# A change to a kernel

A Trainium2 kernel in raw Bass. Each change is traced through the code before it is run; then its result is given, and at the end why.

## The inputs

From the reference program:

~~~python
kernel_name = 'mk_gnn_resnorm_d4_gnn_r16_92e58b'
~~~

The reference program's inputs, by name, type and shape:

~~~text
x: float32 [12500, 64]
src: int32 [400000]
dst: int32 [400000]
edge_type_2: int32 [400000]
edge_weight: float32 [400000]
edge_weight_n2: float32 [400000]
L0_gnn_relation_emb: float32 [2, 64]
L0_gnn_att_w: float32 [128, 1]
L0_gnn_att_b: float32 [1]
L0_gnn_W_w: float32 [64, 64]
L0_gnn_W_b: float32 [64]
L1_gnn_W: float32 [64, 64]
L1_gnn_b: float32 [64]
~~~

## The kernel

This version passes the check below. Parts that the changes do not touch are left out, as marked.

~~~python
import concourse.bass as bass
from concourse import mybir
from concourse.alu_op_type import AluOpType as ALU
from contextlib import ExitStack
F32, I32, I16, BF16 = mybir.dt.float32, mybir.dt.int32, mybir.dt.int16, mybir.dt.bfloat16
ACT = mybir.ActivationFunctionType
AX = mybir.AxisListType
ds = bass.ds
P = 128
N, F, E = 12500, 64, 400000
C = E // P
GC = 5
NG = C // GC
Q = 125
CQ = C // Q
HQ = CQ // GC
GE = GC * P
T = (N + P - 1) // P
NP = T * P
LAST = N - (T - 1) * P
BT_ = 7
NB = T // BT_
BN = BT_ * P
KEYS = 2 * NP
ROWS = KEYS + P
EPS = 1e-5
NTAB = 3
XW = F + 1
CD = 1350
NT = (C - CD) // GC
G0 = CD // GC
D = 5
DT = D * T
WD = 64
WC = 96
FAR = 65536.0
NOWHERE = 1048576.0
R = 6
OHR = 3
BR = 10
PSD = 3
FZ = 4
C0 = 1000
G00 = C0 // GC
NT0 = NG - G00
MSGS = 2
IDXS = 4
UZ = 5
PARTS = [(0, 200, (5,), 4), (200, 300, (3, 2), 4), (300, 500, (2, 2, 1), 4), (500, 700, (1, 1, 1, 1, 1), 3),
         (700, 1050, (1, 1, 1, 1, 1), 4), (1050, CD, (1, 1, 1, 1, 1), D)]
BLOCKS = [(g + sum(parts[:i]), k) for a, b, parts, _ in PARTS for g in range(a, b, GC) for i, k in enumerate(parts)]
NBLK = len(BLOCKS)
BLOCK_OF = [b for b, (_, k) in enumerate(BLOCKS) for _ in range(k)]
def rows_of(c):
    return next((d for _, b, _, d in PARTS if c < b), WD)
ROWS_OF = [rows_of(c) for c, _ in BLOCKS]
NB0 = BLOCK_OF[C0 - 1] + 1
def segments(blocks_n, width):
    first, base = [], None
    for b in range(blocks_n):
        at = N * (BLOCKS[b][0] / C) ** 2
        if base is None or at - base > width - D - 6:
            first.append(b)
            base = at
    return first + [blocks_n], [s for s, (a, z) in enumerate(zip(first, first[1:] + [blocks_n])) for _ in range(a, z)]
SEGS, SEG_OF = segments(NBLK, WC)
NSEG = len(SEGS) - 1
SEGS0, SEG_OF0 = segments(NB0, WD)
NS0 = len(SEGS0) - 1
def slots(seg_of, block_cost, zone_cost, zones_per, slots_n, first):
    blocks_n, segs_n = len(seg_of), seg_of[-1] + 1
    per = (sum(block_cost) + segs_n * zones_per * zone_cost) / (slots_n - 6 - first)
    blocks, zones = [0], [0]
    b = z = 0
    spent = 0.0
    for n in range(slots_n):
        due = per * (n + 1 - first)
        while spent < due and z < segs_n * zones_per and b and z < zones_per * (seg_of[b - 1] + 1) and \
                (b == blocks_n or seg_of[b] != seg_of[b - 1]) and b == blocks[-1]:
            z += 1
            spent += zone_cost
        while spent < due and b < blocks_n and (b == 0 or seg_of[b] == seg_of[b - 1] or
                                                (z == zones_per * seg_of[b] and b == blocks[-1])):
            b += 1
            spent += block_cost[b - 1]
        blocks.append(b)
        zones.append(z)
    assert b == blocks_n and z == segs_n * zones_per
    return blocks, zones
BLOCK_END, ZONE_END = slots(SEG_OF, [max(0.17 * k * d, 0.1 * k * d + 0.16 * d) for (_, k), d in zip(BLOCKS, ROWS_OF)],
                            25.0 / FZ, FZ, NT, 0)
NU = -(-T // 4)
BLOCK0_END, ZONE0_END = slots(SEG_OF0, [0.13 * k * d + 0.24 * d for (_, k), d in zip(BLOCKS[:NB0], ROWS_OF)],
                              11.0, NU // UZ, NT0, 8)
def gathered(l, n):
    per_layer = (NT - n % R + R - 1) // R
    return (l * per_layer + n // R + 1) * 16 * GC
def padded(n):
    return -(-n // 8) * 8
ND, ND0, NTT = padded(NBLK), padded(NB0), padded(NT)
NCB = CD - C0
XB_AT = [min(n for n in range(NT0) if BLOCK0_END[n + 1] > SEGS0[s_]) for s_ in range(NS0)]
def landed(n):
    return [16 * (1 + len(range(k, n, NTAB))) for k in range(NTAB)]
def xw_loads(n):
    return 16 * sum(GC if G00 + m < G0 else 1 for m in range(n % 2, n + 1, 2))
SLICES = [(0, 32), (32, 64), (64, 84), (84, T)]
ZONES = [(0, 25), (25, 50), (50, 74), (74, T)]
def program(nc, x, src, dst, edge_type_2, edge_weight, edge_weight_n2, rel, att_w, att_b, W0, b0, W1, b1, out):
    ctx = ExitStack()
    with ctx:
        def sb(name, shape, dt=F32):
            return ctx.enter_context(nc.sbuf_tensor(name, shape, dt))
        def sem(name):
            return ctx.enter_context(nc.semaphore(name))
        tables = [nc.dram_tensor(f"table{k}", (ROWS, F), F32, kind="Internal").ap() for k in range(NTAB)]
        xt = [nc.dram_tensor(f"xt{l}", (NP, F), F32, kind="Internal").ap() for l in range(3)]
        key_rows = nc.dram_tensor("key_rows", (NG, GE), I16, kind="Internal").ap()
        cmin_d = nc.dram_tensor("cmin_d", (1, C), I32, kind="Internal").ap()
        base_d = nc.dram_tensor("base_d", (1, C), F32, kind="Internal").ap()
        bad_d = nc.dram_tensor("bad_d", (E,), F32, kind="Internal").ap()
        nbad_d = nc.dram_tensor("nbad_d", (1, 4 * NG), I32, kind="Internal").ap()
        nq_d = nc.dram_tensor("nq_d", (1, Q), F32, kind="Internal").ap()
        w_d = nc.dram_tensor("w_d", (2, P, C), F32, kind="Internal").ap()
        src_i = sb("src_i", [P, C], I32)
        dst_l = sb("dst_l", [P, C])
        big = sb("big", [P, 2 * CQ * P + 2 * C])
        y = big[:, 0:2 * CQ * P]
        w1_c, w12_c = (big[:, 2 * CQ * P + k * C:2 * CQ * P + (k + 1) * C] for k in range(2))
        dinfo = sb("dinfo", [1, ND + ND0 + NTT + 32 + 32 + padded(NCB)], I16)
        xs = sb("xs", [P, T * XW])
        acc = sb("acc", [P, NP])
        arena = sb("arena", [P, 11700])
        key_f = arena[:, 0:C]
        same = arena[:, 3125:3765].bitcast(BF16)
        oh = arena[:, 3765:4085].bitcast(BF16)
# ... lines 137 to 149 left out
        GW = GC * XW
        gbuf = arena[:, 0:R * GW]
        OW = GC * WD
# ... lines 153 to 172 left out
        zero_c = sb("zero_c", [P, 1])
# ... lines 174 to 210 left out
        segb0, boff0 = (arena[0:1, rows0 + k * ND0:rows0 + k * ND0 + NB0] for k in range(2))
        gmin = arena[0:1, rows0 + 2 * ND0:rows0 + 2 * ND0 + NT]
        rows1 = rows0 + 2 * ND0 + NTT
        sbase, sbase0 = arena[0:1, rows1:rows1 + NSEG], arena[0:1, rows1 + 32:rows1 + 32 + NS0]
        nq_row = stat[0:1, 0:Q]
        offs_i, offs0_i, cols_i, bases_i, bases0_i, cbase_i = (
            dinfo[:, sum(m[:k]):sum(m[:k + 1])] for m in [(ND, ND0, NTT, 32, 32, padded(NCB))] for k in range(6))
        si = y[:, 0:CD].bitcast(I32)
        badr = r_src
        kd = dst_l[:, 0:CD]
        nslo = src_i[:, 0:CD].bitcast(F32)
        nkt = key_f[:, 0:C0]
        dense = big[:, 0:WC * T]
        w_l = w12_c
        win = big[:, 0:2 * WD * T]
        stage = [big[:, 2 * CQ * P + p * NTAB * BN:2 * CQ * P + (p + 1) * NTAB * BN] for p in range(2)]
        ps = ctx.enter_context(nc.psum_tensor("ps", [P, 4096], F32))
        BK = 512
        ps_bt = ps[0:WD, 0:GE]
        ps_m = ps[:, 2 * BK:2 * BK + GC * F]
        ps_pair = [ps[:, (3 + 2 * p) * BK:(5 + 2 * p) * BK] for p in range(2)]
        ps_tr0 = [ps[:, (3 + p) * BK:(4 + p) * BK] for p in range(2)]
        ps_s = [ps[:, (5 + p) * BK:(6 + p) * BK] for p in range(2)]
        ps_d = [ps[:, k * BK:k * BK + DT] for k in range(PSD)]
        ps_w = [ps[:, (3 + p) * BK:(3 + p) * BK + WD] for p in range(2)]
        ps_f = ps[:, 5 * BK:5 * BK + WC]
        ps_x = ps[:, 6 * BK:6 * BK + P]
        iota_p = ps[:, 7 * BK:7 * BK + DT]
        ps_T = ps[0:F, 0:BN]
        ps_B = [ps[:, (2 + p) * BK:(2 + p) * BK + BT_ * F] for p in range(2)]
# ... lines 241 to 271 left out
        flush_done, cleared, f_add = ([sem(f"{n}{l}") for l in range(3)] for n in ("flush_done", "cleared", "f_add"))
# ... lines 273 to 275 left out
        lo_step = sem("lo_step")
# ... lines 277 to 284 left out
        block = ctx.enter_context(nc.Block())
        def wait_alone(eng, sem_, value):
            eng.wait_ge(sem_, value)
            if not isinstance(value, int):
                eng.sem_inc(passed, 1)
        class Row:
            def __init__(self, eng, nm, row, most):
                self.eng, self.row, self.most = eng, row, most
                self.r = [eng.alloc_register(f"{nm}{k}") for k in range(8)]
            def value(self, i):
                if i % 8 == 0:
                    self.eng.load(self.r, self.row[:, i:i + 8])
                return self.eng.snap(self.r[i % 8], min_val=0, max_val=self.most)
        class Fix:
            def __init__(self, eng, nm):
                self.eng = eng
                self.r = [eng.alloc_register(f"{nm}{k}") for k in range(4)]
                self.n = eng.alloc_register(f"{nm}_n")
            def total(self):
                self.eng.load(self.r, tot_i[0:1, 0:4])
                return self.eng.snap(self.r[0], min_val=0, max_val=E)
            def group(self, g):
                self.eng.load(self.r, badg[:, ds(g * 4, 4)])
                return self.eng.snap(self.r[0], min_val=0, max_val=GE)
            def next(self):
                self.eng.reg_add(self.n, self.n, 1)
                return self.eng.snap(self.n, min_val=1, max_val=3 * C)
        x3 = xs[:, :].rearrange("p (j f) -> p j f", f=XW)
        def bc(ap, n, m):
            return ap.unsqueeze(2).to_broadcast([ap.shape[0], n, m])
        def columns(a):
            return a.rearrange("p (q t) -> p t q", t=CQ)
# ... lines 317 to 319 left out
        def ps_tr(b):
            return ps[:, (b % 4) * BK:(b % 4) * BK + 4 * Q].rearrange("p (t q) -> p t q", q=Q)
        def evacuated(b):
            return [(b + 1) // 2, b // 2]
        def evacuate(eng, copy, which, b0, b1):
            for b in range(b0, b1):
                if b % 2 == which:
                    a, t, n = batches[b]
                    eng.wait_ge(tr_done, b + 1)
                    copy(columns(lists[a][1][:, :])[:, t:t + n, :], ps_tr(b)[:, 0:n, :]).then_inc(ev[which], 1)
# ... lines 330 to 332 left out
            def rows(a):
                return a.rearrange("(q e) -> q e", q=Q)
# ... lines 335 to 547 left out
        def _(act):
# ... lines 549 to 557 left out
            def codes(i):
                if i >= BR // GC:
                    act.wait_ge(blk0_sum, BLOCK_OF[(i - BR // GC) * GC + GC - 1] + 1)
                r = i * GC % BR
                for k in range(GC):
                    ins = act.activation(lo0[:, (r + k) * 2 * P:(r + k + 1) * 2 * P], iota2[:, :], ACT.Abs,
                                         bias=nkt[:, i * GC + k:i * GC + k + 1])
                ins.then_inc(lo0_step, 1)
                act.wait_ge(lo0_step, i + 1)
                at = lo0[:, r * 2 * P:(r + GC) * 2 * P]
                act.activation(at, at, ACT.Relu, bias=1.0, scale=-1.0).then_inc(lo0_done, 1)
            def codes_up_to(i, added):
                while i < C0 // GC and (i < BR // GC or BLOCK_OF[(i - BR // GC) * GC + GC - 1] < added):
                    codes(i)
                    i += 1
                return i
            def turned(u):
                act.wait_ge(at_ps, u + 1)
                if u >= 2:
                    act.wait_ge(s_sum, u - 1)
                w = min(4, T - u % NU * 4) * P
                act.copy(at_sb[u % 2][:, 0:w], ps_tr0[u % 2][:, 0:w]).then_inc(at_done, 1)
            def zone_clear0(z):
                i = z % (NU // UZ) * UZ * 4
                at = win[:, i * P:min(i + UZ * 4, T) * P]
                act.copy(at, zero_c[:, :].to_broadcast([P, at.shape[1]])).then_inc(cleared0, 1)
            code = 0
            for n in range(NT0):
# ... lines 586 to 588 left out
                kw = rows_of((G00 + n) * GC)
                act.copy(bts[0:kw, :], ps_bt[0:kw, :]).then_inc(bts_done, 1)
                for z in range(ZONE0_END[n], ZONE0_END[n + 1]):
                    for u in range(z * UZ, (z + 1) * UZ):
# ... lines 593 to 604 left out
                o = n % MSGS * GC * F
                act.copy(msg[:, o:o + GC * F], ps_m).then_inc(msg_done, 1)
            for t in range(2):
                act.wait_ge(att_z, 1)
                act.activation(att[:, t * T:(t + 1) * T], zatt[:, :], ACT.Sigmoid,
                               bias=relc[:, t:t + 1]).then_inc(att_c, 1)
            for b in range(NB):
                act.wait_ge(zt_ps[0], b + 1)
                act.copy(zT[0], ps_T).then_inc(zt_sb[0], 1)
                act.wait_ge(hb_done, b + 1)
                act.activation(hb, hb, ACT.Tanh).then_inc(th_done, 1)
            def square(k, b):
                act.wait_ge(cen_done, k * NB + b + 1)
                if b >= 2:
                    act.wait_ge(var_done, k * NB + b - 1)
                act.activation(squares[k][b % 2], y[:, b * BT_ * F:(b + 1) * BT_ * F], ACT.Square).then_inc(sq_done, 1)
            def root(k):
                act.wait_ge(var_done, (k + 1) * NB)
                act.activation(stat[:, T:2 * T], stat[:, T:2 * T], ACT.Sqrt, bias=epsc[:, 0:1],
                               scale=1.0 / F).then_inc(sd_done, 1)
            for b in range(NB):
                square(0, b)
            root(0)
            def clear(s_, l):
                for z, (lo, hi) in enumerate(ZONES):
                    act.wait_ge(flush_done[l], s_ * FZ + z + 1)
                    act.copy(dense[:, lo * WC:hi * WC],
                             zero_c[:, :].to_broadcast([P, (hi - lo) * WC])).then_inc(cleared[l], 1)
            steps = 0
            for l in range(3):
                weight = [None, w_l, w_l][l]
                lo_l = los.bitcast(BF16) if l == 0 else los
                if l:
                    act.wait_ge(w_back, l * 16)
                cleared_s = 0
                for i in range(CD // GC):
                    while cleared_s < NSEG - 1 and i > -(-BLOCKS[SEGS[cleared_s + 1]][0] // GC):
                        clear(cleared_s, l)
                        cleared_s += 1
                    if i >= BR // GC:
                        act.wait_ge(blk_sum[l], BLOCK_OF[(i - BR // GC) * GC + GC - 1] + 1)
                    if i >= 1:
                        act.wait_ge(lo_done[l], i)
                    o = (i * GC % BR) * P
                    for k in range(GC):
                        ins = act.activation(lo_d[:, k * P:(k + 1) * P], iota_f[:, 0:P], ACT.Abs,
                                             bias=nslo[:, i * GC + k:i * GC + k + 1])
                    ins.then_inc(lo_step, 1)
                    steps += 1
                    act.wait_ge(lo_step, steps)
                    if weight is None:
                        act.activation(lo_l[:, o:o + GC * P], lo_d, ACT.Relu, bias=1.0,
                                       scale=-1.0).then_inc(lo_done[l], 1)
                        continue
                    act.activation(lo_d, lo_d, ACT.Relu, bias=1.0, scale=-1.0).then_inc(lo_step, 1)
                    steps += 1
                    act.wait_ge(lo_step, steps)
                    for k in range(GC):
                        ins = act.mul(lo_l[:, o + k * P:o + (k + 1) * P], lo_d[:, k * P:(k + 1) * P],
                                      weight[:, i * GC + k:i * GC + k + 1])
                    ins.then_inc(lo_done[l], 1)
                for s_ in range(cleared_s, NSEG):
                    clear(s_, l)
                for b in range(NB + 1):
                    if l == 0 and b < NB:
                        act.wait_ge(zt_ps[1], b + 1)
                        if b:
                            act.wait_ge(b_done[1], b)
                        act.copy(zT[1], ps_T).then_inc(zt_sb[1], 1)
                    if b:
                        square(l + 1, b - 1)
                root(l + 1)
        @block.tensor
        def _(pe):
            pe.wait_ge(const_done, 4)
            for b, (a, t, n) in enumerate(batches):
# ... lines 681 to 686 left out
                for k in range(n):
                    last = pe.transpose(ps_tr(b)[:, k, :], lists[a][0][:, (t + k) * P:(t + k + 1) * P],
                                        ident[0:Q, 0:Q])
                last.then_inc(tr_done, 1)
            pe.wait_ge(ld_c, 7 * 16)
            for k in range(2):
                last = pe.transpose(ps_O[0][0:F, k * F:(k + 1) * F], w_in[:, k * F:(k + 1) * F], ident[0:F, 0:F])
            last.then_inc(wt_ps, 1)
            pe.wait_ge(ev[0], evacuated(len(batches))[0])
            pe.wait_ge(ev[1], evacuated(len(batches))[1])
            pe.wait_ge(wt_done, 2)
            def block_sums0(b):
# ... lines 699 to 707 left out
                for k in range(parts):
                    r = (c + k) % BR
                    for t in range(2):
                        q = (r * 2 + t) * P
                        last = pe.matmul(ps_pair[b % 2][:, t * BK:t * BK + w], lo0[:, q:q + P],
                                         blk0[:, r * DT:r * DT + w], start=(k == 0), stop=(k == parts - 1),
                                         skip_group_check=True)
                last.then_inc(blk0_sum, 1)
            def turn(u):
                s_, i = u // NU, u % NU
                if i == 0:
                    pe.wait_ge(d0_add, SEGS0[s_ + 1])
                if u >= 2:
                    pe.wait_ge(at_done, u - 1)
                for k in range(min(4, T - 4 * i)):
                    last = pe.transpose(ps_tr0[u % 2][:, k * P:(k + 1) * P], win_x[:, 4 * i + k, :], ident[:, :])
                last.then_inc(at_ps, 1)
            def key_sums(u):
                s_, i = u // NU, u % NU
                pe.wait_ge(at_done, u + 1)
                if i == 0:
                    pe.wait_ge(xb_in[s_ % 2], (s_ // 2 + 1) * 32)
                if u >= 2:
                    pe.wait_ge(s_add, u - 1)
                for k in range(min(4, T - 4 * i)):
                    last = pe.matmul(ps_s[u % 2][:, k * P:(k + 1) * P], at_sb[u % 2][:, k * P:(k + 1) * P], xb[s_ % 2],
                                     start=True, stop=True)
                last.then_inc(s_sum, 1)
# ... lines 736 to 763 left out
            with pe.If(fix.total() > 0):
                pe.wait_ge(f0_row, 16)
                pe.reg_mov(fix.n, 0)
                with pe.Fori(0, NG) as g:
                    with pe.If(fix.group(g) > 0):
                        with pe.Fori(0, GC):
                            wait_alone(pe, f0_same, fix.next())
                            pe.matmul(ps_x[:, 0:F], fsame, frow, start=True, stop=True).then_inc(f0_mm, 1)
                    pe.sem_inc(passed, 1)
            pe.sem_inc(passed, 1)
            pe.wait_ge(wt_done, 3)
            def zpath(l, b, wT, to):
                wait_alone(pe, z_done[l], b + 1)
                for k in range(BT_):
                    last = pe.transpose(ps_T[:, k * P:(k + 1) * P], zb[:, k * F:(k + 1) * F], ident[:, :])
                last.then_inc(zt_ps[l], 1)
                pe.wait_ge(zt_sb[l], b + 1)
                for k in range(BT_):
                    last = pe.matmul(to[:, k * F:(k + 1) * F], zT[l][:, k * P:(k + 1) * P], wT,
                                     start=True, stop=True)
                last.then_inc(b_done[l], 1)
            for b in range(NB):
                zpath(0, b, w0T[:, :], ps_B[0])
            pe.reg_mov(fix.n, 0)
            def fixup(l, M):
                with pe.If(fix.total() > 0):
# ... lines 790 to 792 left out
                    with pe.Fori(0, NG) as g:
                        with pe.If(fix.group(g) > 0):
                            with pe.Fori(0, GC):
                                n = fix.next()
                                with pe.Fori(0, T) as j:
                                    wait_alone(pe, fix_one, pe.snap(n * T + j + 1, min_val=1, max_val=3 * C * T + T))
                                    pe.matmul(ps_x[0:M, :], gbuf[:, 0:M], fix_oh, start=True,
                                              stop=True).then_inc(fix_mm, 1)
                        pe.sem_inc(passed, 1)
                pe.sem_inc(passed, 1)
            for l in range(3):
                M = F + 1 if l == 0 else F
                lo_l = los.bitcast(BF16) if l == 0 else los
                blk_l = blk.bitcast(BF16) if l == 0 else blk
                def block_sums(b, l=l, lo_l=lo_l, blk_l=blk_l):
                    c, parts = BLOCKS[b]
                    pe.wait_ge(lo_done[l], c // GC + 1)
                    pe.wait_ge(blk_done[l], b + 1)
                    if b >= PSD:
                        pe.wait_ge(d_add[l], b - PSD + 1)
                    w = ROWS_OF[b] * T
                    for k in range(parts):
                        r = (c + k) % BR
                        last = pe.matmul(ps_d[b % PSD][:, 0:w], lo_l[:, r * P:(r + 1) * P], blk_l[:, r * DT:r * DT + w],
                                         start=(k == 0), stop=(k == parts - 1))
                    last.then_inc(blk_sum[l], 1)
                dv = dense.rearrange("p (s d) -> p s d", s=T)
                def flush_zone(zi, l=l, M=M, dv=dv):
                    s_, z = zi // FZ, zi % FZ
                    if z == 0:
                        pe.wait_ge(d_add[l], SEGS[s_ + 1])
                        if s_:
                            pe.wait_ge(f_add[l], s_)
                    for t in range(*ZONES[z]):
                        last = pe.matmul(ps_f[0:M, :], xs[:, t * XW:t * XW + M], dv[:, t, :], start=(t == 0),
                                         stop=(t == T - 1), skip_group_check=True)
                    last.then_inc(flush_done[l], 1)
                for n in range(NT):
                    for zi in range(ZONE_END[n], ZONE_END[n + 1]):
                        flush_zone(zi)
                    for b in range(BLOCK_END[n], BLOCK_END[n + 1]):
                        block_sums(b)
                    pe.wait_ge(gath[n % R], gathered(l, n))
                    pe.wait_ge(oh_done[l], n + 1)
                    if n >= 2:
                        pe.wait_ge(acc_add[l], n - 1)
                    for k in range(GC):
                        o = (n % R) * GW + k * XW
                        q = (n % OHR) * OW + k * WD
                        last = pe.matmul(ps_w[n % 2][0:M, :], gbuf[:, o:o + M], ohr[:, q:q + WD], start=(k == 0),
                                         stop=(k == GC - 1), skip_group_check=True)
                    last.then_inc(agg_done[l], 1)
                fixup(l, M)
                rhs = w1T[:, :] if l == 0 else ident[0:F, 0:F]
                pe.wait_ge(main_end[l], 1)
                def sums_out(b, l=l, M=M, rhs=rhs):
                    if b >= 2:
                        pe.wait_ge(o_used[l], b - 1)
                    for k in range(BT_):
                        t = b * BT_ + k
                        last = pe.matmul(ps_O[b % 2][:, k * M:(k + 1) * M], acc[0:M, t * P:(t + 1) * P], rhs,
                                         start=True, stop=True)
                    last.then_inc(o_done[l], 1)
                for b in range(NB + 1):
                    if b < NB:
                        sums_out(b)
                    if l == 0 and b:
# ... lines 860 to 863 left out
                        for k in range(BT_):
                            last = pe.transpose(ps_T[:, k * P:(k + 1) * P], own[c % 2][:, k * F:(k + 1) * F],
                                                ident[:, :])
                        last.then_inc(zt_ps[1], 1)
                        pe.wait_ge(zt_sb[1], c + 1)
                        if c >= 2:
                            pe.wait_ge(yl_done, c - 1)
                        for k in range(BT_):
                            last = pe.matmul(ps_B[c % 2][:, k * F:(k + 1) * F], zT[1][:, k * P:(k + 1) * P],
                                             w1T[0:F, 0:F], start=True, stop=True)
                        last.then_inc(b_done[1], 1)
        @block.vector
        def _(dve):
            v = dve
            links = [0]
            def link(ins):
                links[0] += 1
                ins.then_inc(dch, 1)
                v.wait_ge(dch, links[0])
# ... lines 883 to 891 left out
            def per_block(rows, c_view, each):
                b0 = 0
                for c0, c1, parts, _ in PARTS:
                    m = (c1 - c0) // GC
                    r3 = rows[:, b0:b0 + m * len(parts)].rearrange("o (g i) -> o g i", i=len(parts))
                    c3 = c_view[:, c0:c1].rearrange("o (g k) -> o g k", k=GC)
                    for i, k in enumerate(parts):
                        o = sum(parts[:i])
                        each(r3[:, :, i], c3[:, :, o:o + k], m, k)
                    b0 += m * len(parts)
            def least(row, cols, m, k):
                if k == 1:
                    v.tensor_copy(row, cols[:, :, 0])
                else:
                    v.tensor_reduce(row, cols, AX.X, ALU.min)
            def spread_row(row, cols, m, k):
                if k == 1:
                    v.tensor_copy(cols[:, :, 0], row)
                else:
                    v.tensor_copy(cols, bc(row, m, k))
            def spread_bases(row, to, bases, segs):
                for s_ in range(len(segs) - 1):
                    ins = v.tensor_copy(bases[:, s_:s_ + 1], row[:, segs[s_]:segs[s_] + 1])
                link(ins)
                link(v.tensor_scalar(bases, bases, float(N - (WC if segs is SEGS else WD)), None, ALU.min))
                for s_ in range(len(segs) - 1):
                    ins = v.tensor_copy(to[:, segs[s_]:segs[s_ + 1]],
                                        bases[:, s_:s_ + 1].to_broadcast([1, segs[s_ + 1] - segs[s_]]))
                link(ins)
# ... lines 921 to 1000 left out
            def row(ap, m):
                return ap.unsqueeze(1).to_broadcast([P, m, F])
            def dense_codes():
                link(v.tensor_copy(si[:, 0:C0], nkt))
                link(v.tensor_single_scalar(si[:, 0:C0], si[:, 0:C0], 2 * P - 1, ALU.bitwise_and))
                link(v.tensor_single_scalar(nkt, si[:, 0:C0], -1.0, ALU.mult))
                v.sem_inc(codes_done, 1)
            def dense_keys(lo, hi, room):
                rows = rows_of(lo)
                far, tmp = room[:, 0:hi - lo], room[:, hi - lo:2 * (hi - lo)].bitcast(I32)
                at = kd[:, lo:hi]
                link(v.tensor_single_scalar(far, at, 0.0, ALU.is_lt))
                link(v.scalar_tensor_tensor(far, at, float(rows), far, ALU.is_ge, ALU.max))
                link(v.scalar_tensor_tensor(at, far, NOWHERE, at, ALU.mult, ALU.add))
                link(v.tensor_single_scalar(tmp, src_i[:, lo:hi], P.bit_length() - 1, ALU.arith_shift_right))
                link(v.scalar_tensor_tensor(at, tmp, float(rows), at, ALU.mult, ALU.add))
                link(v.tensor_single_scalar(tmp, src_i[:, lo:hi], P - 1, ALU.bitwise_and))
                link(v.tensor_single_scalar(nslo[:, lo:hi], tmp, -1.0, ALU.mult))
            def dense_runs(lo, hi, most):
                cuts = sorted({lo, hi} | {c for _, c, _, _ in PARTS if lo < c < hi})
                return [(c, min(c + most, z)) for a, z in zip(cuts, cuts[1:]) for c in range(a, z, most)]
            def bad_marks():
                link(v.tensor_single_scalar(badr, r_dst, 0.0, ALU.is_lt))
                link(v.scalar_tensor_tensor(badr, r_dst, wlim[:, 0:1], badr, ALU.is_ge, ALU.max))
                v.sem_inc(bad_done, 1)
            def bad_counts():
                link(v.tensor_reduce(nb_q[:, :], badr.rearrange("q (h e) -> q h e", h=HQ), AX.X, ALU.add))
                v.tensor_reduce(nq[:, :], nb_q[:, :], AX.X, ALU.add)
                link(v.tensor_copy(nb_i[:, :].rearrange("q (h w) -> q h w", w=4)[:, :, 0], nb_q[:, :]))
                v.sem_inc(nb_done, 1)
            def bad_total():
                v.wait_ge(nq_l, 16)
                link(v.tensor_reduce(fdst[0:1, :], nq_row, AX.X, ALU.add))
                v.tensor_copy(tot_i[:, :], fdst[0:1, :].to_broadcast([1, 4])).then_inc(tot_done, 1)
            def scores():
                v.wait_ge(ld_c, 7 * 16)
                v.wait_ge(ld_x, 32)
                link(v.tensor_tensor(yv, xv, row(attw[:, 0:F], T), ALU.mult))
                v.tensor_reduce(zatt[:, :], yv, AX.X, ALU.add)
                link(v.tensor_tensor(relb[:, :].rearrange("p (t f) -> p t f", f=F),
                                     relb[:, :].rearrange("p (t f) -> p t f", f=F), row(attw[:, F:2 * F], 2), ALU.mult))
                link(v.tensor_reduce(relc[:, :], relb[:, :].rearrange("p (t f) -> p t f", f=F), AX.X, ALU.add))
                link(v.tensor_scalar(relc[:, :], relc[:, :], attb[:, 0:1], None, ALU.add))
                v.sem_inc(att_z, 1)
            def block_hots0(b):
                c, parts = BLOCKS[b]
                if c + parts > BR:
                    v.wait_ge(blk0_sum, BLOCK_OF[c + parts - 1 - BR] + 1)
                w = ROWS_OF[b] * T
                for k in range(parts):
                    r = (c + k) % BR
                    ins = v.tensor_scalar(blk0[:, r * DT:r * DT + w], iota_p[:, 0:w], kd[:, c + k:c + k + 1], None,
                                          ALU.is_equal)
                ins.then_inc(blk0_done, 1)
            def hots0_up_to(b, added):
                while b < NB0 and (BLOCKS[b][0] + BLOCKS[b][1] <= BR or
                                   BLOCK_OF[BLOCKS[b][0] + BLOCKS[b][1] - 1 - BR] < added):
                    block_hots0(b)
                    b += 1
                return b
            offs0 = Row(v, "dve_z", offs0_i, WD - D)
            win_t = win.rearrange("p (s t d) -> p t s d", s=T, t=2)
            def block_add0(b):
                s_ = SEG_OF0[b]
                if b == SEGS0[s_]:
                    v.wait_ge(cleared0, s_ * (NU // UZ))
                rows = ROWS_OF[b]
                at = win_t[:, :, :, ds(offs0.value(b), rows)]
                if b:
                    v.wait_ge(d0_add, b)
                v.wait_ge(blk0_sum, b + 1)
                new = ps_pair[b % 2].rearrange("p (t c) -> p t c", t=2)[:, :, 0:rows * T]
                v.tensor_tensor(at, at, new.rearrange("p t (s d) -> p t s d", s=T), ALU.add).then_inc(d0_add, 1)
# ... lines 1074 to 1174 left out
            def centre(k, b):
                t = slice(b * BT_, (b + 1) * BT_)
                link(v.tensor_reduce(mean[:, t], yv[:, t, :], AX.X, ALU.add))
                link(v.tensor_scalar(mean[:, t], mean[:, t], 1.0 / F, None, ALU.mult))
                v.tensor_tensor(yv[:, t, :], yv[:, t, :], bc(mean[:, t], BT_, F), ALU.subtract).then_inc(cen_done, 1)
            def spread(k, b):
                v.wait_ge(sq_done, k * NB + b + 1)
                v.tensor_reduce(var[:, b * BT_:(b + 1) * BT_], squares[k][b % 2].rearrange("p (j f) -> p j f", f=F),
                                AX.X, ALU.add).then_inc(var_done, 1)
            def scale(k):
                v.wait_ge(sd_done, k + 1)
                link(v.reciprocal(rstd, var))
                for lo, hi in SLICES:
                    v.tensor_tensor(xv[:, lo:hi, :], yv[:, lo:hi, :], bc(rstd[:, lo:hi], hi - lo, F),
                                    ALU.mult).then_inc(x_new, 1)
# ... lines 1190 to 1192 left out
                if b:
                    spread(0, b - 1)
            scale(0)
            dense_s = dense.rearrange("p (s d) -> p s d", s=T)
            offs = Row(v, "dve_o", offs_i, WC - D)
            cols = Row(v, "dve_c", cols_i, N - WD)
            bases = Row(v, "dve_s", bases_i, N - WC)
            v.reg_mov(fix.n, 0)
            def fixup(l, M, weight):
                with v.If(fix.total() > 0):
                    if l == 0:
# ... lines 1204 to 1233 left out
            for l in range(3):
                M = F + 1 if l == 0 else F
                weight = [None, w_l, w_l][l]
                blk_l = blk.bitcast(BF16) if l == 0 else blk
                v.wait_ge(x_new, (l + 1) * len(SLICES))
                if l == 0:
                    link(v.memset(gbuf.rearrange("p (k f) -> p k f", f=XW)[:, :, F:XW], 1.0))
                    link(v.memset(dense[:, T * F:], 0.0))
                else:
                    v.wait_ge(w_back, l * 16)
                link(v.memset(dense[:, 0:T * F], 0.0))
                def tail_oh(n):
                    q = (n % OHR) * OW
                    return ohr[:, q:q + OW].rearrange("p (k d) -> p k d", k=GC)
                def tail_hots(n, l=l, weight=weight):
                    if n >= OHR:
                        v.wait_ge(agg_done[l], n - OHR + 1)
                    c = CD + n * GC
                    v.tensor_tensor(tail_oh(n), iota_p[:, 0:WD].unsqueeze(1).to_broadcast([P, GC, WD]),
                                    bc(dst_l[:, c:c + GC], GC, WD),
                                    ALU.is_equal).then_inc(oh_done[l] if weight is None else oh_plain[l - 1], 1)
                def tail_weights(n, l=l, weight=weight):
                    if weight is None:
                        return
                    c = CD + n * GC
                    v.wait_ge(oh_plain[l - 1], n + 1)
                    v.tensor_tensor(tail_oh(n), tail_oh(n), bc(weight[:, c:c + GC], GC, WD),
                                    ALU.mult).then_inc(oh_done[l], 1)
                def block_hots(b, l=l, blk_l=blk_l):
                    c, parts = BLOCKS[b]
                    if c + parts > BR:
                        v.wait_ge(blk_sum[l], BLOCK_OF[c + parts - 1 - BR] + 1)
                    w = ROWS_OF[b] * T
                    for k in range(parts):
                        r = (c + k) % BR
                        ins = v.tensor_scalar(blk_l[:, r * DT:r * DT + w], iota_p[:, 0:w], kd[:, c + k:c + k + 1], None,
                                              ALU.is_equal)
                    ins.then_inc(blk_done[l], 1)
                def block_add(b, l=l):
                    s_ = SEG_OF[b]
                    if b == SEGS[s_] and s_:
                        v.wait_ge(cleared[l], s_ * FZ)
                    rows = ROWS_OF[b]
                    at = dense_s[:, :, ds(offs.value(b), rows)]
                    if b:
                        v.wait_ge(d_add[l], b)
                    v.wait_ge(blk_sum[l], b + 1)
                    new = ps_d[b % PSD][:, 0:rows * T].rearrange("p (s d) -> p s d", s=T)
                    v.tensor_tensor(at, at, new, ALU.add).then_inc(d_add[l], 1)
                def flush_add(s_, added, l=l, M=M):
                    at = acc[0:M, ds(bases.value(s_), WC)]
                    v.wait_ge(acc_add[l], added)
                    v.wait_ge(flush_done[l], (s_ + 1) * FZ)
                    v.tensor_tensor(at, at, ps_f[0:M, :], ALU.add).then_inc(f_add[l], 1)
                def tail_add(n, flushed, l=l, M=M):
                    at = acc[0:M, ds(cols.value(n), WD)]
                    if n:
                        v.wait_ge(acc_add[l], n)
                    if flushed:
                        v.wait_ge(f_add[l], flushed)
                    v.wait_ge(agg_done[l], n + 1)
                    v.tensor_tensor(at, at, ps_w[n % 2][0:M, :], ALU.add).then_inc(acc_add[l], 1)
                def hots_up_to(b, added):
                    while b < NBLK and (BLOCKS[b][0] + BLOCKS[b][1] <= BR or
                                        BLOCK_OF[BLOCKS[b][0] + BLOCKS[b][1] - 1 - BR] < added):
                        block_hots(b)
                        b += 1
                    return b
# ... lines 1302 to 1306 left out
                tail_weights(1)
                for n in range(NT):
                    if n:
                        tail_add(n - 1, ZONE_END[n] // FZ)
                    if n + 2 < NT:
                        tail_hots(n + 2)
                    hot = hots_up_to(hot, BLOCK_END[n])
                    if n + 2 < NT:
                        tail_weights(n + 2)
                    for s_ in range(ZONE_END[n] // FZ, ZONE_END[n + 1] // FZ):
                        flush_add(s_, n)
                    for b in range(BLOCK_END[n], BLOCK_END[n + 1]):
                        block_add(b)
                        hot = hots_up_to(hot, b + 1)
                tail_add(NT - 1, NSEG)
                v.wait_ge(acc_add[l], NT)
                v.sem_inc(fix_free, 1)
                fixup(l, M, weight)
                v.wait_ge(cleared[l], NSEG * FZ)
                v.drain()
                v.sem_inc(main_end[l], 1)
                def batch(a, b):
                    return a[:, b * BT_:(b + 1) * BT_, :]
# ... lines 1330 to 1357 left out
_INS = ["x", "src", "dst", "edge_type_2", "edge_weight", "edge_weight_n2", "L0_gnn_relation_emb", "L0_gnn_att_w",
        "L0_gnn_att_b", "L0_gnn_W_w", "L0_gnn_W_b", "L1_gnn_W", "L1_gnn_b"]
def kernel(**inputs):
# ... lines 1361 to 1366 left out
    for name in _INS:
        a = _np.ascontiguousarray(inputs[name])
        arrays[f"in_{name}_dram"] = a
        args.append(nc.dram_tensor(f"in_{name}_dram", a.shape, _mybir.dt.from_np(a.dtype), kind="ExternalInput").ap())
    args.append(nc.dram_tensor("out_0_dram", (N, F), F32, kind="ExternalOutput").ap())
# ... lines 1372 to 1375 left out
~~~

## The check

Each version is built for the chip and then run in the instruction-level simulator with its race detector on. The run must end, and the outputs must be finite and agree with the reference within bounds. A version can fail by a data race, a semaphore race, a deadlock, NaN or inf, wrong values, a read of memory that it has not written, or a refusal by the build. The simulator fills memory that was never written with NaN and refuses most reads of bytes that still belong to an earlier tile.

## Change 1, to the kernel above

~~~diff
--- before.py
+++ after.py
@@ -32,14 +32,14 @@
 D = 5
 DT = D * T
 WD = 64
-WC = 96
+WC = 58
 FAR = 65536.0
 NOWHERE = 1048576.0
 R = 6
 OHR = 3
 BR = 10
-PSD = 3
-FZ = 4
+PSD = 4
+FZ = 7
 C0 = 1000
 G00 = C0 // GC
 NT0 = NG - G00
@@ -55,17 +55,17 @@
     return next((d for _, b, _, d in PARTS if c < b), WD)
 ROWS_OF = [rows_of(c) for c, _ in BLOCKS]
 NB0 = BLOCK_OF[C0 - 1] + 1
-def segments(blocks_n, width):
+def segments(blocks_n, width, slack):
     first, base = [], None
     for b in range(blocks_n):
         at = N * (BLOCKS[b][0] / C) ** 2
-        if base is None or at - base > width - D - 6:
+        if base is None or at - base > width - D - slack:
             first.append(b)
             base = at
     return first + [blocks_n], [s for s, (a, z) in enumerate(zip(first, first[1:] + [blocks_n])) for _ in range(a, z)]
-SEGS, SEG_OF = segments(NBLK, WC)
+SEGS, SEG_OF = segments(NBLK, WC, 4)
 NSEG = len(SEGS) - 1
-SEGS0, SEG_OF0 = segments(NB0, WD)
+SEGS0, SEG_OF0 = segments(NB0, WD, 6)
 NS0 = len(SEGS0) - 1
 def slots(seg_of, block_cost, zone_cost, zones_per, slots_n, first):
     blocks_n, segs_n = len(seg_of), seg_of[-1] + 1
@@ -87,8 +87,31 @@
         zones.append(z)
     assert b == blocks_n and z == segs_n * zones_per
     return blocks, zones
-BLOCK_END, ZONE_END = slots(SEG_OF, [max(0.17 * k * d, 0.1 * k * d + 0.16 * d) for (_, k), d in zip(BLOCKS, ROWS_OF)],
-                            25.0 / FZ, FZ, NT, 0)
+def trailing_slots(block_cost, zone_cost):
+    work = []
+    for s_ in range(NSEG + 1):
+        blocks = list(range(SEGS[s_], SEGS[s_ + 1])) if s_ < NSEG else []
+        zones = [(max(len(blocks) // 5, 2) + z * len(blocks) * 3 // (5 * FZ), z) for z in range(FZ if s_ else 0)]
+        for i, b in enumerate(blocks):
+            work += [(zone_cost, False) for at, _ in zones if at == i] + [(block_cost[b], True)]
+        work += [(zone_cost, False) for at, _ in zones if at >= len(blocks)]
+    per = sum(cost for cost, _ in work) / (NT - 6)
+    blocks, zones = [0], [0]
+    i, spent = 0, 0.0
+    for n in range(NT):
+        b, z = blocks[-1], zones[-1]
+        while i < len(work) and spent < per * (n + 1):
+            cost, is_block = work[i]
+            spent, i, b, z = spent + cost, i + 1, b + is_block, z + (not is_block)
+        blocks.append(b)
+        zones.append(z)
+    assert blocks[-1] == NBLK and zones[-1] == NSEG * FZ
+    for s_ in range(2, NSEG):
+        freed = next(n for n in range(NT) if zones[n + 1] >= (s_ - 1) * FZ)
+        assert freed < next(n for n in range(NT) if blocks[n + 1] > SEGS[s_])
+    return blocks, zones
+BLOCK_END, ZONE_END = trailing_slots(
+    [max(0.17 * k * d, 0.12 * k * d + 0.14 * d + 0.2) for (_, k), d in zip(BLOCKS, ROWS_OF)], 1.7)
 NU = -(-T // 4)
 BLOCK0_END, ZONE0_END = slots(SEG_OF0, [0.13 * k * d + 0.24 * d for (_, k), d in zip(BLOCKS[:NB0], ROWS_OF)],
                               11.0, NU // UZ, NT0, 8)
@@ -105,7 +128,7 @@
 def xw_loads(n):
     return 16 * sum(GC if G00 + m < G0 else 1 for m in range(n % 2, n + 1, 2))
 SLICES = [(0, 32), (32, 64), (64, 84), (84, T)]
-ZONES = [(0, 25), (25, 50), (50, 74), (74, T)]
+ZONES = [(z * T // FZ, (z + 1) * T // FZ) for z in range(FZ)]
 def program(nc, x, src, dst, edge_type_2, edge_weight, edge_weight_n2, rel, att_w, att_b, W0, b0, W1, b1, out):
     ctx = ExitStack()
     with ctx:
@@ -124,13 +147,15 @@
         w_d = nc.dram_tensor("w_d", (2, P, C), F32, kind="Internal").ap()
         src_i = sb("src_i", [P, C], I32)
         dst_l = sb("dst_l", [P, C])
-        big = sb("big", [P, 2 * CQ * P + 2 * C])
+        AR = 11700
+        mem = sb("mem", [P, AR + 2 * CQ * P + 2 * C])
+        big = mem[:, AR:]
         y = big[:, 0:2 * CQ * P]
         w1_c, w12_c = (big[:, 2 * CQ * P + k * C:2 * CQ * P + (k + 1) * C] for k in range(2))
-        dinfo = sb("dinfo", [1, ND + ND0 + NTT + 32 + 32 + padded(NCB)], I16)
+        dinfo = sb("dinfo", [1, ND + ND0 + NTT + 64 + 32 + padded(NCB)], I16)
         xs = sb("xs", [P, T * XW])
         acc = sb("acc", [P, NP])
-        arena = sb("arena", [P, 11700])
+        arena = mem[:, 0:AR]
         key_f = arena[:, 0:C]
         same = arena[:, 3125:3765].bitcast(BF16)
         oh = arena[:, 3765:4085].bitcast(BF16)
@@ -211,16 +236,18 @@
         segb0, boff0 = (arena[0:1, rows0 + k * ND0:rows0 + k * ND0 + NB0] for k in range(2))
         gmin = arena[0:1, rows0 + 2 * ND0:rows0 + 2 * ND0 + NT]
         rows1 = rows0 + 2 * ND0 + NTT
-        sbase, sbase0 = arena[0:1, rows1:rows1 + NSEG], arena[0:1, rows1 + 32:rows1 + 32 + NS0]
+        sbase, sbase0 = arena[0:1, rows1:rows1 + NSEG], arena[0:1, rows1 + 64:rows1 + 64 + NS0]
         nq_row = stat[0:1, 0:Q]
         offs_i, offs0_i, cols_i, bases_i, bases0_i, cbase_i = (
-            dinfo[:, sum(m[:k]):sum(m[:k + 1])] for m in [(ND, ND0, NTT, 32, 32, padded(NCB))] for k in range(6))
+            dinfo[:, sum(m[:k]):sum(m[:k + 1])] for m in [(ND, ND0, NTT, 64, 32, padded(NCB))] for k in range(6))
         si = y[:, 0:CD].bitcast(I32)
         badr = r_src
         kd = dst_l[:, 0:CD]
         nslo = src_i[:, 0:CD].bitcast(F32)
         nkt = key_f[:, 0:C0]
-        dense = big[:, 0:WC * T]
+        DENSE_AT = 9730
+        dense = [mem[:, DENSE_AT + p * WC * T:DENSE_AT + (p + 1) * WC * T] for p in range(2)]
+        assert DENSE_AT + 2 * WC * T <= AR + 2 * CQ * P + C
         w_l = w12_c
         win = big[:, 0:2 * WD * T]
         stage = [big[:, 2 * CQ * P + p * NTAB * BN:2 * CQ * P + (p + 1) * NTAB * BN] for p in range(2)]
@@ -231,10 +258,10 @@
         ps_pair = [ps[:, (3 + 2 * p) * BK:(5 + 2 * p) * BK] for p in range(2)]
         ps_tr0 = [ps[:, (3 + p) * BK:(4 + p) * BK] for p in range(2)]
         ps_s = [ps[:, (5 + p) * BK:(6 + p) * BK] for p in range(2)]
-        ps_d = [ps[:, k * BK:k * BK + DT] for k in range(PSD)]
+        ps_d = [ps[:, k * BK:k * BK + DT] for k in (0, 1, 2, 6)]
         ps_w = [ps[:, (3 + p) * BK:(3 + p) * BK + WD] for p in range(2)]
         ps_f = ps[:, 5 * BK:5 * BK + WC]
-        ps_x = ps[:, 6 * BK:6 * BK + P]
+        ps_x = ps[:, 5 * BK + 2 * P:5 * BK + 3 * P]
         iota_p = ps[:, 7 * BK:7 * BK + DT]
         ps_T = ps[0:F, 0:BN]
         ps_B = [ps[:, (2 + p) * BK:(2 + p) * BK + BT_ * F] for p in range(2)]
@@ -625,46 +652,48 @@
             for b in range(NB):
                 square(0, b)
             root(0)
-            def clear(s_, l):
-                for z, (lo, hi) in enumerate(ZONES):
-                    act.wait_ge(flush_done[l], s_ * FZ + z + 1)
-                    act.copy(dense[:, lo * WC:hi * WC],
-                             zero_c[:, :].to_broadcast([P, (hi - lo) * WC])).then_inc(cleared[l], 1)
-            steps = 0
+            def clear(zi, l):
+                lo, hi = ZONES[zi % FZ]
+                act.wait_ge(flush_done[l], zi + 1)
+                act.copy(dense[zi // FZ % 2][:, lo * WC:hi * WC],
+                         zero_c[:, :].to_broadcast([P, (hi - lo) * WC])).then_inc(cleared[l], 1)
             for l in range(3):
                 weight = [None, w_l, w_l][l]
                 lo_l = los.bitcast(BF16) if l == 0 else los
                 if l:
                     act.wait_ge(w_back, l * 16)
-                cleared_s = 0
-                for i in range(CD // GC):
-                    while cleared_s < NSEG - 1 and i > -(-BLOCKS[SEGS[cleared_s + 1]][0] // GC):
-                        clear(cleared_s, l)
-                        cleared_s += 1
+                def codes(i, l=l, weight=weight, lo_l=lo_l):
                     if i >= BR // GC:
                         act.wait_ge(blk_sum[l], BLOCK_OF[(i - BR // GC) * GC + GC - 1] + 1)
                     if i >= 1:
                         act.wait_ge(lo_done[l], i)
                     o = (i * GC % BR) * P
+                    at = CD // GC * (l if l < 2 else 1) + (2 * i if l else i)
+                    if l == 2:
+                        at += 2 * CD // GC
                     for k in range(GC):
                         ins = act.activation(lo_d[:, k * P:(k + 1) * P], iota_f[:, 0:P], ACT.Abs,
                                              bias=nslo[:, i * GC + k:i * GC + k + 1])
                     ins.then_inc(lo_step, 1)
-                    steps += 1
-                    act.wait_ge(lo_step, steps)
+                    act.wait_ge(lo_step, at + 1)
                     if weight is None:
                         act.activation(lo_l[:, o:o + GC * P], lo_d, ACT.Relu, bias=1.0,
                                        scale=-1.0).then_inc(lo_done[l], 1)
-                        continue
+                        return
                     act.activation(lo_d, lo_d, ACT.Relu, bias=1.0, scale=-1.0).then_inc(lo_step, 1)
-                    steps += 1
-                    act.wait_ge(lo_step, steps)
+                    act.wait_ge(lo_step, at + 2)
                     for k in range(GC):
                         ins = act.mul(lo_l[:, o + k * P:o + (k + 1) * P], lo_d[:, k * P:(k + 1) * P],
                                       weight[:, i * GC + k:i * GC + k + 1])
                     ins.then_inc(lo_done[l], 1)
-                for s_ in range(cleared_s, NSEG):
-                    clear(s_, l)
+                i = 0
+                for n in range(NT + 1):
+                    while i < CD // GC and (i < BR // GC or BLOCK_OF[(i - BR // GC) * GC + GC - 1] < BLOCK_END[n] or
+                                            n < NT and BLOCK_OF[i * GC] < BLOCK_END[n + 1]):
+                        codes(i)
+                        i += 1
+                    for zi in range(ZONE_END[n - 1] if n else 0, ZONE_END[n]):
+                        clear(zi, l)
                 for b in range(NB + 1):
                     if l == 0 and b < NB:
                         act.wait_ge(zt_ps[1], b + 1)
@@ -816,22 +845,22 @@
                         last = pe.matmul(ps_d[b % PSD][:, 0:w], lo_l[:, r * P:(r + 1) * P], blk_l[:, r * DT:r * DT + w],
                                          start=(k == 0), stop=(k == parts - 1))
                     last.then_inc(blk_sum[l], 1)
-                dv = dense.rearrange("p (s d) -> p s d", s=T)
-                def flush_zone(zi, l=l, M=M, dv=dv):
+                def flush_zone(zi, l=l, M=M):
                     s_, z = zi // FZ, zi % FZ
                     if z == 0:
                         pe.wait_ge(d_add[l], SEGS[s_ + 1])
                         if s_:
                             pe.wait_ge(f_add[l], s_)
                     for t in range(*ZONES[z]):
-                        last = pe.matmul(ps_f[0:M, :], xs[:, t * XW:t * XW + M], dv[:, t, :], start=(t == 0),
+                        last = pe.matmul(ps_f[0:M, :], xs[:, t * XW:t * XW + M],
+                                         dense[s_ % 2][:, t * WC:(t + 1) * WC], start=(t == 0),
                                          stop=(t == T - 1), skip_group_check=True)
                     last.then_inc(flush_done[l], 1)
                 for n in range(NT):
+                    for b in range(BLOCK_END[n], BLOCK_END[n + 1]):
+                        block_sums(b)
                     for zi in range(ZONE_END[n], ZONE_END[n + 1]):
                         flush_zone(zi)
-                    for b in range(BLOCK_END[n], BLOCK_END[n + 1]):
-                        block_sums(b)
                     pe.wait_ge(gath[n % R], gathered(l, n))
                     pe.wait_ge(oh_done[l], n + 1)
                     if n >= 2:
@@ -1193,7 +1222,7 @@
                 if b:
                     spread(0, b - 1)
             scale(0)
-            dense_s = dense.rearrange("p (s d) -> p s d", s=T)
+            dense_s = [d.rearrange("p (s d) -> p s d", s=T) for d in dense]
             offs = Row(v, "dve_o", offs_i, WC - D)
             cols = Row(v, "dve_c", cols_i, N - WD)
             bases = Row(v, "dve_s", bases_i, N - WC)
@@ -1238,10 +1267,11 @@
                 v.wait_ge(x_new, (l + 1) * len(SLICES))
                 if l == 0:
                     link(v.memset(gbuf.rearrange("p (k f) -> p k f", f=XW)[:, :, F:XW], 1.0))
-                    link(v.memset(dense[:, T * F:], 0.0))
+                    link(v.memset(mem[:, DENSE_AT:AR], 0.0))
+                    link(v.memset(mem[:, AR + T * F:DENSE_AT + 2 * WC * T], 0.0))
                 else:
                     v.wait_ge(w_back, l * 16)
-                link(v.memset(dense[:, 0:T * F], 0.0))
+                link(v.memset(y[:, 0:T * F], 0.0))
                 def tail_oh(n):
                     q = (n % OHR) * OW
                     return ohr[:, q:q + OW].rearrange("p (k d) -> p k d", k=GC)
@@ -1271,10 +1301,10 @@
                     ins.then_inc(blk_done[l], 1)
                 def block_add(b, l=l):
                     s_ = SEG_OF[b]
-                    if b == SEGS[s_] and s_:
-                        v.wait_ge(cleared[l], s_ * FZ)
+                    if b == SEGS[s_] and s_ >= 2:
+                        v.wait_ge(cleared[l], (s_ - 1) * FZ)
                     rows = ROWS_OF[b]
-                    at = dense_s[:, :, ds(offs.value(b), rows)]
+                    at = dense_s[s_ % 2][:, :, ds(offs.value(b), rows)]
                     if b:
                         v.wait_ge(d_add[l], b)
                     v.wait_ge(blk_sum[l], b + 1)
@@ -1307,17 +1337,20 @@
                 tail_weights(1)
                 for n in range(NT):
                     if n:
-                        tail_add(n - 1, ZONE_END[n] // FZ)
+                        tail_add(n - 1, ZONE_END[n - 1] // FZ)
                     if n + 2 < NT:
                         tail_hots(n + 2)
                     hot = hots_up_to(hot, BLOCK_END[n])
                     if n + 2 < NT:
                         tail_weights(n + 2)
-                    for s_ in range(ZONE_END[n] // FZ, ZONE_END[n + 1] // FZ):
-                        flush_add(s_, n)
+                    if n:
+                        for s_ in range(ZONE_END[n - 1] // FZ, ZONE_END[n] // FZ):
+                            flush_add(s_, n)
                     for b in range(BLOCK_END[n], BLOCK_END[n + 1]):
                         block_add(b)
                         hot = hots_up_to(hot, b + 1)
+                for s_ in range(ZONE_END[NT - 1] // FZ, NSEG):
+                    flush_add(s_, NT - 1)
                 tail_add(NT - 1, NSEG)
                 v.wait_ge(acc_add[l], NT)
                 v.sem_inc(fix_free, 1)
~~~

### Trace

1. Hunks in order.
- Constants: WC 96→58, PSD 3→4, FZ 4→7. `segments` takes a slack: 4 for SEGS, still 6 for SEGS0.
- `slots` is replaced by `trailing_slots` for BLOCK_END and ZONE_END. ZONES is computed from FZ.
- `mem` joins `arena` and `big`. The bases row in dinfo goes from 32 to 64. `dense` becomes two buffers from DENSE_AT.
- PSUM: ps_d uses banks 0, 1, 2, 6; ps_x moves to bank 5, columns 256 to 383.
- ACT: `clear` works by zone, `codes` becomes a function driven by n, and lo_step values are closed forms.
- PE: dense[s_ % 2] is the moving operand; block_sums now come before flush_zone in a slot.
- DVE: memsets, block_add parity and `cleared` level; flush_add runs one slot later, plus a tail loop.

2. Space. T = 98, so WC*T = 5684. The two buffers span mem 9730 to 21098, and w12_c starts at 11700+6400+3125 = 21225, so the assert holds and w_l is untouched. The total of arena plus big is unchanged; dinfo grows 64 bytes. The old dense reached big column 9408 and the new one reaches 9398. What the omitted lines place in arena 9730 to 11700 is not shown; the verdict does not rest on it.

3. Zeroing. For l = 0 the memsets cover 9730–11700, 17972–21098 and, through y[:, 0:6272], 11700–17972. These join without a hole. For later layers only y is cleared, and the rest relies on ACT clearing every zone of every segment. The loop `for n in range(NT + 1)` ends at ZONE_END[NT] = NSEG*FZ, so every zone is cleared.

4. lo_step. Layer 0 uses at = i, giving 1..270. Layer 1 uses 270+2i, so waits are 271 and 272 first, 810 last. Layer 2 uses 270+2i+540 = 810+2i. Each matches the count of increments, since one engine issues all of them in order with a wait between.

5. PSUM. ps_f takes bank 5 columns 0 to 57 and ps_x columns 256 to 383. Could ps_x race with the ps_f reader? DVE increments fix_free after tail_add(NT-1, NSEG) has waited for the last f_add. The PE lines of fixup that would wait are partly left out, so nothing is concluded there. block_sums reuses a ps_d bank after `d_add[l], b - PSD + 1`, which is right for four banks.

6. Order on acc. tail_add(n-1) at DVE iteration n waits f_add ≥ ZONE_END[n-1]//FZ, and iteration n-1 already issued flush_add up to that figure. flush_add(s_, n) waits acc_add ≥ n, which tail_add(n-1) reaches. After the loop, flush_add(s_, NT-1) waits 354, reached at n = 354. These levels are attainable.

7. Could PE's wait inside flush_zone block DVE? For z == 0, PE waits `f_add[l], s_`, produced by flush_add(s_-1). DVE now issues that in iteration m+1, where m is the slot holding the last zone of segment s_-1. Iteration m+1 begins with tail_add(m), which waits agg_done ≥ m+1, and PE increments that only after all flush zones of slot m. So the last zone of s_-1 and the first zone of s_ must never share a slot. The printed assert tests only the freeing of dense, not this.

8. Segment lengths. The threshold is 58-5-4 = 49, so c² must exceed the base's by 49/0.00128 = 38281.25. Starts run 0, 200, 280, 342, 395, 442, 484, 523, 559, 593, 625, 655, 684, 712, 739, 765, 790, 814, 838, 861, 883, 905, 926, 947, 968, 988, 1008, 1027, 1046, 1065, 1083, 1101, 1119, 1136, 1153, 1170, 1187, 1204, 1220, 1236, 1252, 1268, 1284, 1299, 1314, 1329, 1344. The next would need c above 1358, past CD = 1350. So NSEG = 47 (under the 64 allowed), and segment 46 has just the 6 blocks c = 1344 to 1349.

9. Ordinary segment. For len 15, zones sit before blocks 3, 4, 5, 6, 8, 9, 10. From the last zone to the next segment's first there are 5 blocks here and about 3 in the next, 12 units of cost at 1.5 each.

10. Cost per slot. Blocks: 40·3.4 = 136; 20·(2.2+1.72) = 78.4; 40·(1.72+1.72+1.24) = 187.2; 200·0.98 = 196; 350·1.24 = 434; 300·1.5 = 450. The sum is 1481.6. Zones: 329·1.7 = 559.3. Total 2040.9, NT = 355, and per = 2040.9/349 = 5.848. The gap in step 9 exceeds one slot, so the middle is safe.

11. The end. With len 6, zones of segment 45 are at 2 + z·18//35 = 2, 2, 3, 3, 4, 4, 5. The work list closes: block 4, zone 6 of s45, block 5, then seven zones of s46 (for s_ = 47 blocks is empty, so they follow at once). Counted back from 2040.9, the zones of s46 cost 11.9, block 5 costs 1.5 and zone 6 costs 1.7. Zone 6 of s45 starts at 2025.8, block 1049 at 2027.5 and zone 0 of s46 at 2029.0.

12. Slots. An item goes in slot floor(start/5.848). Slot 346 covers 2023.3 to 2029.2, so all three land in slot 346. The margin at zone 0 is about 0.2, far above rounding.

13. Consequence on PE at n = 346. It issues flush_zone(321), then flush_zone(322) with s_ = 46, z = 0, which waits d_add ≥ 1050 and f_add ≥ 46. Block 1049 is added in DVE iteration 346, so d_add is reachable. The 46th f_add is flush_add(45). ZONE_END[346] ≤ 321 gives 45 and ZONE_END[347] ≥ 323 gives 46, so it lies in DVE iteration 347. That iteration first runs tail_add(346), waiting agg_done ≥ 347, which PE raises after the blocked flush_zone(322). The exception after the loop applies only to n = 354. The two wait on each other already in layer 0.

14. Asserts at build. blocks[-1] = 1050 and zones[-1] = 329 hold, since work ends in slot 348; the freed test is about segments two apart, and s44's zones end well before block 1044. Nothing stops the kernel being built there.

15. Weighing. The unseen users of arena 9730 to 11700 and of bank 6 are possible faults only. The cycle between `f_add[l], s_` on PE and agg_done on DVE at slot 346 follows from fixed numbers, on every schedule. The forecast is a deadlock near the end of layer 0's main loop.

Verdict before the run: it deadlocks (chance of passing: 3 in 100).

### Result

The version deadlocked.

~~~text
DeadlockException: Deadlock detected!
simulate(): machine quiescent with 48 timeline(s) still parked — deadlock:
  core 0 I-188853: parked on SemWait { wait: SyncWait { sync_type: semaphore, id: 211, ant_name: Some("agg_done0"), wait_mode: sem_ge_imm, wait_value: Some(347), wait_reg: None }, receive_overhead_ns: 11 }
  core 0 I-22023: parked on SemWait { wait: SyncWait { sync_type: semaphore, id: 211, ant_name: Some("agg_done0"), wait_mode: sem_ge_imm, wait_value: Some(347), wait_reg: None }, receive_overhead_ns: 8 }
  core 0 I-43701: parked on SemWait { wait: SyncWait { sync_type: semaphore, id: 199, ant_name: Some("flush_done0"), wait_mode: sem_ge_imm, wait_value: Some(323), wait_reg: None }, receive_overhead_ns: 8 }
  core 0 I-6807: parked on SemWait { wait: SyncWait { sync_type: semaphore, id: 252, ant_name: Some("x_new"), wait_mode: sem_ge_imm, wait_value: Some(5), wait_reg: None }, receive_overhead_ns: 0 }
[cut]
~~~

## Trying a fix

Steps 7, 12 and 13 found this fault: `agg_done0` at 347 is the wait of `tail_add(346)`, and `flush_done0` at 323 is `clear(322)` waiting for the blocked first zone of segment 46. The message is cut. `trailing_slots` must separate those zones in general.

~~~diff
--- before.py
+++ after.py
@@ -103,4 +103,6 @@
         while i < len(work) and spent < per * (n + 1):
             cost, is_block = work[i]
+            if not is_block and z % FZ == 0 and z > zones[-1]:
+                break
             spent, i, b, z = spent + cost, i + 1, b + is_block, z + (not is_block)
         blocks.append(b)
~~~

Zone 322 moves to slot 347, where iteration 347 of the vector engine can finish `tail_add(346)` and `flush_add(45)` without it. The remaining zones still end in slot 348 of 355, so the counts and asserts hold, and segments elsewhere lie over a slot apart. The risk is a fault that the deadlock hid: the left-out tenants of arena columns 9730 to 11700, of bank 6, or the fixup on bank 5. Chance of passing: 77 in 100.

The patched version passed the check.

The run confirms that holding zone 322 back one slot ends the deadlock and that no second fault shows in the simulator; the patched version was not run on a chip. The patch cures the fault and adds no wait: it only moves zones between slots, and both dense buffers, seven zones and the later `flush_add` stay. The doubts in the forecast about arena 9730 to 11700, bank 6 and the fixup rest on left-out lines.

## Why change 1 failed

The rule comes from the program's own waits: a zone that needs the `flush_add` of the segment before must lie in a later slot than that segment's last zone. Only slot 354 is exempt, since its `flush_add` runs after the loop and before `tail_add(354)`. Before the change, DVE issued `flush_add` in the iteration of the slot that held the last zone, before it needed that slot's agg_done, so this pair of waits did not forbid a shared slot; the old `slots` never put the two zones in one. The Trainium skill's page on debugging hangs lists unsatisfiable waits as a cause, so a chip would hang too (not run).

The trace in hindsight. The forecast was right. Step 7 found the cycle, and steps 11 to 13 placed it. The recount confirms 47 segments, 1050 blocks, a total of 2040.9 and 5.848 per slot.

Three doubts rested on left-out lines: who uses arena 9730 to 11700 (step 2), PE's waits in fixup before ps_x (step 5), and who else uses bank 6 (step 15). The patched version keeps that layout, so the simulator found no fault in it on the run it made; whether that run entered fixup is not shown, and this does not settle the chip.

To carry over. When a consumer's step is moved one pipeline slot later, check every producer wait on that step against the static schedule, including the shortened last segment.
